# A change to a kernel

A Trainium2 kernel in raw Bass. Each change is traced through the code before it is run; then its result is given, and at the end why.

## The inputs

From the reference program:

~~~python
kernel_name = 'mk_gnn_resnorm_d1_gnn_r32_1c1727'
_drawn_inputs = setup_inputs
def setup_inputs(seed: int=0):
    np.random.seed(seed)
    _w = jnp.asarray
    def _rec_inputs():
        import jax
        import jax.numpy as jnp
        _gk = jax.random.key(seed)
        x = -0.001812 + 1 * jax.random.normal(jax.random.fold_in(_gk, 1), (3125, 32), jnp.float32)
        _s = jax.random.randint(jax.random.fold_in(_gk, 2), (25000,), 0, 3125, jnp.int32)
        _d = jax.random.randint(jax.random.fold_in(_gk, 3), (25000,), 0, 3125, jnp.int32)
        _loop = jnp.arange(3125, dtype=jnp.int32)
        src = jnp.concatenate([_s, _d, _loop])
        dst = jnp.concatenate([_d, _s, _loop])
        _o = jnp.argsort(dst, stable=True)
        src = src[_o]
        dst = dst[_o]
        edge_attr_10 = jax.random.uniform(jax.random.fold_in(_gk, 12), (53125, 10), jnp.float32, 0.0, 0.999998)
        edge_attr_3 = 0.00158508 + 0.999651 * jax.random.normal(jax.random.fold_in(_gk, 13), (53125, 3), jnp.float32)
        edge_weight = jax.random.uniform(jax.random.fold_in(_gk, 14), (53125,), jnp.float32, 0.0, 0.999997)
        return (x, src, dst, edge_attr_10, edge_attr_3, edge_weight)
    x, src, dst, edge_attr_10, edge_attr_3, edge_weight = _rec_inputs()
    def _L0_gnn_setup():
        import jax, jax.numpy as jnp
        import numpy as np
        SQRT3 = 3.0 ** 0.5
        def _mlp(emb, w1, w2):
            h = jax.nn.relu(emb @ w1 / jnp.sqrt(jnp.float32(w1.shape[0])))
            return h @ w2 / jnp.sqrt(jnp.float32(w2.shape[0]))
        key = jax.random.key(seed)
        ks = jax.random.split(key, 10)
        N, E = (10000, 5000)
        x = jax.random.normal(ks[0], (N, 32), jnp.float32)
        edge_src = jax.random.randint(ks[1], (E,), 0, N)
        edge_dst = jax.random.randint(ks[2], (E,), 0, N)
        edge_vec = jax.random.normal(ks[3], (E, 3), jnp.float32)
        emb = jax.random.uniform(ks[4], (E, 10), jnp.float32)
        norm = jax.random.uniform(ks[5], (E,), jnp.float32)
        fc1_w1 = jax.random.normal(ks[6], (10, 16), jnp.float32)
        fc1_w2 = jax.random.normal(ks[7], (16, 512), jnp.float32)
        fc2_w1 = jax.random.normal(ks[8], (10, 16), jnp.float32)
        fc2_w2 = jax.random.normal(ks[9], (16, 384), jnp.float32)
        return dict(x=x, edge_src=edge_src, edge_dst=edge_dst, edge_vec=edge_vec, emb=emb, norm=norm, num_nodes=N, fc1_w1=fc1_w1, fc1_w2=fc1_w2, fc2_w1=fc2_w1, fc2_w2=fc2_w2)
    _L0_gnn_all = _L0_gnn_setup()
    _L0_gnn_in = {k: v for k, v in _L0_gnn_all.items() if k in ('fc1_w1', 'fc1_w2', 'fc2_w1', 'fc2_w2')}
    del _L0_gnn_all
    return {'x': x, 'src': src, 'dst': dst, 'edge_attr_10': edge_attr_10, 'edge_attr_3': edge_attr_3, 'edge_weight': edge_weight, 'L0_gnn_fc1_w1': _L0_gnn_in['fc1_w1'], 'L0_gnn_fc1_w2': _L0_gnn_in['fc1_w2'], 'L0_gnn_fc2_w1': _L0_gnn_in['fc2_w1'], 'L0_gnn_fc2_w2': _L0_gnn_in['fc2_w2']}
def setup_inputs(seed=0):
    import zlib
    import numpy as np
    out = dict(_drawn_inputs(seed))
    spreads = {}
    factors = {}
    for name, (base, spread) in spreads.items():
        noise = np.random.default_rng([zlib.crc32(name.encode()), seed]).standard_normal(out[name].shape)
        drawn = base * np.exp(spread * noise) if base else spread * noise
        out[name] = jnp.asarray(drawn.astype(out[name].dtype))
    for name, factor in factors.items():
        out[name] = (out[name] * factor).astype(out[name].dtype)
    return out
~~~

## The kernel

This version passes the check below. Parts that the changes do not touch are left out, as marked.

~~~python
import math
from contextlib import ExitStack
import concourse.bass as bass
from concourse import mybir
F32 = mybir.dt.float32
BF16 = mybir.dt.bfloat16
I32 = mybir.dt.int32
ALU = mybir.AluOpType
ACT = mybir.ActivationFunctionType
AX = mybir.AxisListType
N = 3125
E = 53125
D = 32
TE = 128
T = 4
BE = TE * T
NB = -(-E // BE)
EP = NB * BE
TILES = NB * T
WIN = 42
PARTS = 3
WK = PARTS * WIN
OH = 10
P = 125
NT = N // P
OC = 40
CHUNK = 32 * NT
HALVES = ((0, 13), (13, NT))
SQRT3 = math.sqrt(3.0)
EPS = 1e-5
def program(nc, xp, xt, src_t, dst_t, base_t, bases_row, emb, vec_t, wgt, w1rep, w2a, w2b, out):
    ctx = ExitStack()
    with ctx:
        def sb(name, shape, dt=F32):
            return ctx.enter_context(nc.sbuf_tensor(name, shape, dt))
        def sem(name):
            return ctx.enter_context(nc.semaphore(name))
# ... lines 38 to 41 left out
        iota = sb("iota", [128, P])
        rank_i = sb("rank_i", [128, PARTS, WIN], I32)
        rank = sb("rank", [128, WK], BF16)
        strip_sum = sb("strip_sum", [128, D])
        sel_w = sb("sel_w", [128, 8])
        rep_m = sb("rep_m", [128, 16, 8])
        w_first = sb("w_first", [42, 128])
        w_f = sb("w_f", [128, 128])
        w_z = sb("w_z", [128, 2, D])
        no_rows = sb("no_rows", [WIN, PARTS, D], BF16)
        src_i = sb("src_i", [128, TILES], I32)
        dst_i = sb("dst_i", [128, TILES], I32)
        dst_f = sb("dst_f", [128, TILES])
        base_i = sb("base_i", [128, NB], I32)
        base_f = sb("base_f", [128, NB])
        bases = sb("bases", [1, NB], I32)
        place = sb("place", [128, TILES], BF16)
        wgt_s = sb("wgt_s", [128, TILES])
        r4 = sb("r4", [128, TILES, 4])
        ext = sb("ext", [128, 1])
        misfits = sb("misfits", [1, 1], I32)
        x_dram = nc.dram_tensor("x_dram", (PARTS, N + WIN, D), BF16, kind="Internal").ap()
        xs_r = [sb(f"xs{n}", [128, T, D]) for n in range(4)]
        window_r = [sb(f"window{n}", [WK, D], BF16) for n in range(3)]
        oh_r = [sb(f"oh{n}", [128, T, WK], BF16) for n in range(OH)]
        oht_r = [sb(f"oht{n}", [WK, BE], BF16) for n in range(2)]
        emb_r = [sb(f"emb{n}", [42, BE]) for n in range(3)]
        fe_r = [sb(f"fe{n}", [128, T, 4, 32]) for n in range(2)]
        along = sb("along", [128, T, 3, 16])
        pair = sb("pair", [128, T, 16])
        f_r = [sb(f"f{n}", [128, BE]) for n in range(2)]
        h1_r = [sb(f"h1_{n}", [128, BE]) for n in range(2)]
        h2_r = [sb(f"h2_{n}", [128, BE]) for n in range(3)]
        p_s = sb("p_s", [128, 4, BE])
        z_s = sb("z_s", [128, 4, BE])
        u_r = [sb(f"u{n}", [128, BE]) for n in range(2)]
        m1 = sb("m1", [128, T, 4, 16])
        m2 = sb("m2", [128, T, 2, 16])
# ... lines 80 to 83 left out
        acc = sb("acc", [128, 4 * CHUNK])
        eo_all = sb("eo_all", [128, NB, T, OC])
        late = eo_all[:].rearrange("p b t c -> p (b t c)")
        at = [20 * T * OC]
        def early(rows, size):
            first = at[0]
            at[0] += size
            assert at[0] <= NB * T * OC
            return late[0:rows, first:first + size]
        xt_s = early(P, NT * D).rearrange("p (m c) -> p m c", m=NT)
        x_rest = early(P, NT * D).rearrange("p (m c) -> p m c", m=NT)
        x_part = early(P, PARTS * NT * D // 2).bitcast(BF16).rearrange("p (n m c) -> p n m c", n=PARTS, m=NT)
        vt = early(128, 3 * TILES).rearrange("p (e k) -> p e k", k=3)
        n2_t = early(128, TILES)
        nrm_t = early(128, TILES)
        inv_t = early(128, TILES)
        tmp_t = early(128, TILES)
        place_f = early(128, TILES)
        bad = early(128, TILES)
        w2a_s = early(128, 2 * 128).rearrange("p (n c) -> p n c", n=2)
        xd = sb("xd", [128, T, D])
        dst_w = sb("dst_w", [128, T])
        eo_s = z_s[:, 0, 0:T * D].rearrange("p (t d) -> p t d", t=T)
        oh_w = z_s[:, 1:3, :].rearrange("p a e -> p (a e)")[:, 0:T * P].rearrange("p (t m) -> p t m", t=T)
        centre = sb("centre", [128, D])
        xt_n = sb("xt_n", [128, CHUNK])
# ... lines 110 to 112 left out
        ps = ctx.enter_context(nc.psum_tensor("ps", [128, 8, 512], F32))
        f_ps = ps[:, 4, :]
        s2_ps = ps[:, 5, :]
        h1_ps = ps[:, 5, :]
        rows_ps = ps[:, 4, 0:T * D].rearrange("p (t d) -> p t d", t=T)
        h2_ps = ps[:, 7, :]
        node_ps = ps[:, 6, 0:WIN]
        oht_ps = ps[0:WK, 6, :].bitcast(BF16)[:, 0:BE]
        e_ps = ps[:, 7, :].rearrange("p (t g c) -> p t g c", t=T, g=4)
        src_loaded = sem("src_loaded")
# ... lines 123 to 126 left out
        weights_loaded = sem("weights_loaded")
# ... lines 128 to 141 left out
        x_stored = sem("x_stored")
        weights_ready = sem("weights_ready")
        place_ready = sem("place_ready")
        r4_ready = sem("r4_ready")
        gathered = [sem(f"gathered{n}") for n in range(4)]
        rows_final = sem("rows_final")
        dst_gathered = sem("dst_gathered")
        window_loaded = [sem(f"window_loaded{n}") for n in range(3)]
        emb_loaded = [sem(f"emb_loaded{n}") for n in range(3)]
        oh_made = sem("oh_made")
        oht_turned = sem("oht_turned")
        oht_copied = sem("oht_copied")
        rows_done = sem("rows_done")
        rows_copied = sem("rows_copied")
        fe_copied = sem("fe_copied")
        fe_step = sem("fe_step")
# ... lines 158 to 160 left out
        f_copied = sem("f_copied")
        h1_done = sem("h1_done")
        h2_done = sem("h2_done")
        h1_ready = sem("h1_ready")
        h2_ready = sem("h2_ready")
# ... lines 166 to 196 left out
        def real(m):
            return 0 <= m < NB
        STEPS = range(-5, NB + 3)
        @block.sync
        def _(sp):
            def load_window(m):
                if m >= 3:
                    sp.wait_ge(rows_done, m - 2)
                base = sp.value_load(bases[0:1, m:m + 1], min_val=0, max_val=N - 1)
                sp.dma_start(window_r[m % 3][:], x_dram[:, bass.ds(base, WIN), :]).then_inc(window_loaded[m % 3], 16)
            def load_emb(m):
                if m >= 3:
                    sp.wait_ge(h2_done, m - 2)
                for first in (0, 32):
                    sp.dma_start(emb_r[m % 3][first:first + 10], emb[:, m * BE:m * BE + BE]).then_inc(emb_loaded[m % 3], 16)
            sp.dma_start(src_i[:], src_t).then_inc(src_loaded, 16)
            sp.dma_start(xt_s, xp.rearrange("(p m) c -> p m c", p=P)).then_inc(xt_loaded, 16)
            sp.dma_start(dst_i[:], dst_t).then_inc(dst_loaded, 16)
            sp.dma_start(base_i[:], base_t).then_inc(dst_loaded, 16)
            sp.dma_start(bases[:], bases_row).then_inc(bases_loaded, 16)
            load_emb(0)
            load_emb(1)
            load_emb(2)
            sp.wait_ge(zeroed, 1)
            sp.dma_start(x_dram[:, N:N + WIN, :].rearrange("n m c -> m n c"), no_rows[:]).then_inc(x_stored, 16)
            for n in range(PARTS):
                sp.wait_ge(x_part_ready, n + 1)
                sp.dma_start(x_dram[n, 0:N, :].rearrange("(p m) c -> p m c", p=P), x_part[:, n, :, :]).then_inc(x_stored, 16)
            sp.wait_ge(bases_loaded, 16)
            sp.wait_ge(x_stored, 64)
            for m in range(3):
                load_window(m)
            for i in STEPS:
                if real(i + 5) and i + 5 >= 3:
                    load_window(i + 5)
                if real(i + 3) and i + 3 >= 3:
                    load_emb(i + 3)
            for n, (first, end) in enumerate(HALVES):
                sp.wait_ge(y_ready, n + 1)
                sp.dma_start(out.rearrange("(p m) d -> p m d", p=P)[:, first:end, :], yn[0:P, first:end, :]).then_inc(stored, 16)
            sp.wait_ge(stored, 32)
        @block.gpsimd
        def _(pool):
            def gather(m, first, end):
                n = m % 4
                if first == 0 and m >= 4:
                    pool.wait_ge(fe_copied, m - 3)
                for t in range(first, end):
                    nc.gpsimd.indirect_dma_start(
                        xs_r[n][:, t, :], None, xp, bass.IndirectOffsetOnAxis(src_i[:, m * T + t:m * T + t + 1], axis=0)
                    ).then_inc(gathered[n], 16)
            def rows_at_destinations(m):
                if m >= 1:
                    pool.wait_ge(rows_final, m)
                for t in range(T):
                    nc.gpsimd.indirect_dma_start(
                        xd[:, t, :], None, xp, bass.IndirectOffsetOnAxis(dst_i[:, m * T + t:m * T + t + 1], axis=0)
                    ).then_inc(dst_gathered, 16)
                pool.wait_ge(dst_gathered, 16 * T * (m + 1))
                pool.wait_ge(rows_copied, m + 1)
                nc.gpsimd.tensor_copy(fe_r[m % 2][:, :, :, 8:16],
                                      xd[:].rearrange("p t (g u) -> p t g u", u=8)).then_inc(rows_final, 1)
            def directions(m):
                fe = fe_r[m % 2]
                r = r4[:, T * m:T * m + T, 1:4].unsqueeze(3).to_broadcast([128, T, 3, 16])
                pool.wait_ge(fe_copied, m + 1)
                pool.wait_ge(rows_copied, m + 1)
                pool.wait_ge(rows_final, m + 1)
                if m >= 1:
                    pool.wait_ge(along_done, m)
                nc.gpsimd.tensor_tensor(along[:], fe[:, :, 1:4, 0:16], r, ALU.mult).then_inc(fe_step, 1)
                nc.gpsimd.tensor_tensor(fe[:, :, 1:4, 16:32], fe[:, :, 0:1, 0:16].to_broadcast([128, T, 3, 16]), r,
                                        ALU.mult).then_inc(directed, 1)
                pool.wait_ge(fe_step, 2 * m + 1)
                nc.gpsimd.tensor_tensor(pair[:], along[:, :, 0, :], along[:, :, 1, :], ALU.add).then_inc(fe_step, 1)
                pool.wait_ge(fe_step, 2 * m + 2)
                nc.gpsimd.tensor_tensor(fe[:, :, 0, 16:32], pair[:], along[:, :, 2, :], ALU.add).then_inc(along_done, 1)
            nc.gpsimd.memset(no_rows[:], 0.0).then_inc(zeroed, 1)
            nc.gpsimd.memset(ones[:], 1.0).then_inc(pool_consts, 1)
            nc.gpsimd.memset(ident[:], 0.0).then_inc(pool_consts, 1)
            nc.gpsimd.iota(iota_i[:], pattern=[[1, P]], base=0, channel_multiplier=0).then_inc(pool_consts, 1)
            nc.gpsimd.iota(rank_i[:], pattern=[[0, PARTS], [1, WIN]], base=0, channel_multiplier=0).then_inc(pool_consts, 1)
            pool.wait_ge(pool_consts, 4)
            nc.gpsimd.affine_select(out=ident[:], in_=ident[:], compare_op=ALU.not_equal, fill=1.0, base=0,
                                    pattern=[[-1, 128]], channel_multiplier=1).then_inc(pool_consts, 1)
            for n in range(2):
                of = xt_s if n == 0 else x_rest
                pool.wait_ge(x_part_ready, n + 1)
                nc.gpsimd.tensor_tensor(x_rest, of, x_part[:, n, :, :], ALU.subtract).then_inc(x_rest_ready, 1)
            pool.wait_ge(src_loaded, 16)
            gather(0, 0, T)
            gather(1, 0, T)
            nc.gpsimd.memset(acc[:], 0.0).then_inc(acc_zeroed, 1)
            pool.wait_ge(r4_ready, 1)
            pool.wait_ge(misfits_ready, 1)
            flag = pool.value_load(misfits[0:1, 0:1], min_val=0, max_val=EP)
            with pool.If(flag):
                for i in STEPS:
                    if real(i + 5) and i + 5 >= 2:
                        gather(i + 5, 0, T)
                    if real(i + 3):
                        rows_at_destinations(i + 3)
                        directions(i + 3)
            with pool.Else():
                pool.sem_inc(rows_final, NB)
                for i in STEPS:
                    if real(i + 5) and i + 5 >= 2:
                        gather(i + 5, 0, 3)
                    if real(i + 3):
                        directions(i + 3)
                    if real(i + 5) and i + 5 >= 2:
                        gather(i + 5, 3, T)
        @block.scalar
        def _(act):
            def tanhs(k):
                act.wait_ge(gsc_done, k + 1)
                nc.scalar.activation(eo_all[:, k, :, 0:16], gsc[:], ACT.Tanh).then_inc(tanh_done, 1)
            def copy_oht(m):
                act.wait_ge(oht_turned, m + 1)
                if m >= 2:
                    act.wait_ge(rows_done, m - 1)
                nc.scalar.copy(oht_r[m % 2][:], oht_ps).then_inc(oht_copied, 1)
            def copy_f(m):
                act.wait_ge(f_turned, m + 1)
                if m >= 2:
                    act.wait_ge(g_done, m - 1)
                nc.scalar.copy(f_r[m % 2][:], f_ps).then_inc(f_copied, 1)
            def copy_u(k):
                act.wait_ge(s2_done, k + 1)
                if k >= 2:
                    act.wait_ge(tr_done, k - 1)
                nc.scalar.copy(u_r[k % 2][:], s2_ps).then_inc(u_ready, 1)
            def copy_sources(m):
                act.wait_ge(gathered[m % 4], 16 * T * (m // 4 + 1))
                if m >= 2:
                    act.wait_ge(f_turned, m - 1)
                nc.scalar.copy(fe_r[m % 2][:, :, :, 0:8], xs_r[m % 4][:].rearrange("p t (g u) -> p t g u", u=8)
                               ).then_inc(fe_copied, 1)
            def copy_rows(m):
                act.wait_ge(rows_done, m + 1)
                if m >= 2:
                    act.wait_ge(f_turned, m - 1)
                nc.scalar.copy(fe_r[m % 2][:, :, :, 8:16], rows_ps.rearrange("p t (g u) -> p t g u", u=8)
                               ).then_inc(rows_copied, 1)
            def copy_one_hot(k):
                act.wait_ge(oh_made, k + 1)
                if k >= 2:
                    act.wait_ge(node_done, k - 1)
                nc.scalar.copy(ohs_r[k % 2][:], oh_r[k % OH][:, :, 0:WIN]).then_inc(ohs_ready, 1)
            def hidden(m):
                act.wait_ge(h1_done, m + 1)
                if m >= 2:
                    act.wait_ge(p_done, 2 * (m - 1))
                nc.scalar.activation(h1_r[m % 2][:], h1_ps, ACT.Relu, scale=1.0 / math.sqrt(10.0)).then_inc(h1_ready, 1)
                act.wait_ge(h2_done, m + 1)
                if m >= 3:
                    act.wait_ge(z_done, 2 * (m - 2))
                nc.scalar.activation(h2_r[m % 3][:], h2_ps, ACT.Relu, scale=1.0 / math.sqrt(10.0)).then_inc(h2_ready, 1)
            act.dma_start(vt, vec_t).then_inc(vect_loaded, 16)
            act.dma_start(w_first[:], w1rep).then_inc(weights_loaded, 16)
            act.dma_start(w2a_s, w2a).then_inc(weights_loaded, 16)
            act.dma_start(w_z[:].rearrange("p n c -> p (n c)"), w2b).then_inc(weights_loaded, 16)
            act.dma_start(wgt_s[:], wgt).then_inc(wgt_loaded, 16)
            act.dma_start(xt_n[:], xt).then_inc(nodes_loaded, 16)
            for n in range(PARTS):
                if n == 0:
                    act.wait_ge(xt_loaded, 16)
                else:
                    act.wait_ge(x_rest_ready, n)
                nc.scalar.copy(x_part[:, n, :, :], xt_s if n == 0 else x_rest).then_inc(x_part_ready, 1)
            act.wait_ge(n2_ready, 1)
            nc.scalar.activation(nrm_t, n2_t, ACT.Sqrt).then_inc(norm_ready, 1)
            for i in STEPS:
                if real(i - 1):
                    copy_u(i - 1)
                if real(i - 2):
                    copy_one_hot(i - 2)
# ... lines 374 to 379 left out
                if real(i + 2):
                    copy_f(i + 2)
                if real(i + 1):
                    hidden(i + 1)
                if real(i + 3):
                    copy_rows(i + 3)
            for n, (first, end) in enumerate(HALVES):
                act.wait_ge(nodes_turned, n + 1)
                nc.scalar.activation(sq[:, first:end, :], yn[:, first:end, :], ACT.Square).then_inc(squared, 1)
            act.wait_ge(var_ready, 1)
            nc.scalar.activation(st[:, 2, :], st[:, 1, :], ACT.Sqrt).then_inc(std_ready, 1)
        @block.vector
        def _(dve):
            setup = [0]
            def link(ins):
                setup[0] += 1
                ins.then_inc(setup_step, 1)
                dve.wait_ge(setup_step, setup[0])
            def one_hot(m):
                if m >= OH:
                    dve.wait_ge(oht_turned, m - OH + 1)
                    dve.wait_ge(ohs_ready, m - OH + 1)
                nc.vector.tensor_tensor(oh_r[m % OH][:], rank[:].unsqueeze(1).to_broadcast([128, T, WK]),
                                        place[:, T * m:T * m + T].unsqueeze(2).to_broadcast([128, T, WK]),
                                        ALU.is_equal).then_inc(oh_made, 1)
            dve.wait_ge(vect_loaded, 16)
            link(nc.vector.tensor_tensor(r4[:, :, 1:4], vt, vt, ALU.mult))
            nc.vector.tensor_reduce(n2_t, r4[:, :, 1:4], AX.X, ALU.add).then_inc(n2_ready, 1)
            dve.wait_ge(dst_loaded, 32)
# ... lines 409 to 415 left out
            nc.vector.tensor_copy(place[:], place_f).then_inc(place_ready, 1)
            link(nc.vector.tensor_scalar(bad, place_f, float(WIN), None, ALU.is_ge))
            link(nc.vector.scalar_tensor_tensor(out=bad, in0=place_f, scalar=0.0, in1=bad, op0=ALU.is_lt, op1=ALU.add))
            nc.vector.tensor_reduce(ext[:], bad, AX.X, ALU.add).then_inc(misfit_parts, 1)
            dve.wait_ge(norm_ready, 1)
            link(nc.vector.reciprocal(inv_t, nrm_t))
            link(nc.vector.tensor_tensor(tmp_t, n2_t, inv_t, ALU.mult))
            link(nc.vector.tensor_tensor(tmp_t, tmp_t, inv_t, ALU.mult))
            link(nc.vector.tensor_scalar(tmp_t, tmp_t, -0.5, 1.5, ALU.mult, ALU.add))
            link(nc.vector.tensor_tensor(inv_t, inv_t, tmp_t, ALU.mult))
            link(nc.vector.memset(r4[:, :, 0:1], 1.0))
            nc.vector.tensor_tensor(r4[:, :, 1:4], vt, inv_t.unsqueeze(2).to_broadcast([128, TILES, 3]),
                                    ALU.mult).then_inc(r4_ready, 1)
            dve.wait_ge(misfit_sum, 1)
            nc.vector.tensor_copy(misfits[:], ps[0:1, 7, 0:1]).then_inc(misfits_ready, 1)
            nc.vector.tensor_copy(iota[:], iota_i[:]).then_inc(consts_ready, 1)
            link(nc.vector.tensor_reduce(strip_sum[:], ident[:].rearrange("p (g c) -> p c g", g=4), AX.X, ALU.add))
            nc.vector.tensor_scalar(centre[:], strip_sum[:], -1.0 / D, None, ALU.add).then_inc(consts_ready, 1)
            link(nc.vector.tensor_reduce(sel_w[:], ident[:].rearrange("p (j c) -> p c j", j=16), AX.X, ALU.add))
            nc.vector.tensor_copy(rep_m[:], sel_w[:].unsqueeze(1).to_broadcast([128, 16, 8])).then_inc(consts_ready, 1)
            c1, c2 = 0.25 / math.sqrt(32.0), 1.0 / 16.0
            dve.wait_ge(weights_loaded, 48)
            link(nc.vector.tensor_scalar(w_f[:], w2a_s[:, 1, :], c1 * SQRT3, None, ALU.mult))
            nc.vector.scalar_tensor_tensor(out=w_f[:], in0=w2a_s[:, 0, :], scalar=c1, in1=w_f[:], op0=ALU.mult,
                                           op1=ALU.add).then_inc(weights_ready, 1)
            link(nc.vector.tensor_scalar(w_z[:], w_z[:], c2, None, ALU.mult))
            nc.vector.tensor_scalar(w_z[:, 0, 16:24], w_z[:, 0, 16:24], SQRT3, None, ALU.mult).then_inc(weights_ready, 1)
            def products(m, a):
                h1 = h1_r[m % 2][:].unsqueeze(1).to_broadcast([128, 2, BE])
                if a == 0:
                    dve.wait_ge(g_done, m + 1)
                    dve.wait_ge(h1_ready, m + 1)
                    if m >= 1:
                        dve.wait_ge(rep_done, 2 * m)
                nc.vector.tensor_tensor(p_s[:, a:a + 2, :], ps[:, a:a + 2, :], h1, ALU.mult).then_inc(p_done, 1)
            def accumulate(k):
                base = dve.value_load(bases[0:1, k:k + 1], min_val=0, max_val=N - 1)
                dve.wait_ge(node_done, k + 1)
                if k >= 1:
                    dve.wait_ge(acc_done, k)
                nodes = acc[:, bass.ds(base, WIN)]
                nc.vector.tensor_tensor(nodes, nodes, node_ps, ALU.add).then_inc(acc_done, 1)
            def outputs(k):
                gates = eo_all[:, k, :, 0:16]
                dve.wait_ge(tanh_done, k + 1)
                nc.vector.tensor_tensor(gates, gates, wgt_s[:, T * k:T * k + T].unsqueeze(2).to_broadcast([128, T, 16]),
                                        ALU.mult).then_inc(weighed, 1)
                dve.wait_ge(e_free, k + 1)
                dve.wait_ge(weighed, k + 1)
                nc.vector.tensor_tensor(eo_all[:, k, :, 16:OC].rearrange("p t (u k) -> p t k u", k=3), m5[:],
                                        eo_all[:, k, :, 0:8].unsqueeze(2).to_broadcast([128, T, 3, 8]),
                                        ALU.mult).then_inc(eo_done, 1)
            def products2(k, a):
                h2 = h2_r[k % 3][:].unsqueeze(1).to_broadcast([128, 2, BE])
                dve.wait_ge(rep_done, 2 * k + 1 + a // 2)
                if a == 0:
                    dve.wait_ge(h2_ready, k + 1)
                    if k >= 1:
                        dve.wait_ge(s2_done, k)
                nc.vector.tensor_tensor(z_s[:, a:a + 2, :], ps[:, a:a + 2, :], h2, ALU.mult).then_inc(z_done, 1)
# ... lines 476 to 520 left out
            with dve.If(flag):
                dve.wait_ge(acc_done, NB)
                nc.vector.memset(acc[:], 0.0).then_inc(fb_step, 1)
                dve.wait_ge(fb_step, 1)
# ... lines 525 to 540 left out
            with dve.Else():
                dve.wait_ge(acc_done, NB)
                nc.vector.engine_nop().then_inc(sums_ready, 1)
            turned = [0]
            def chain(ins):
                turned[0] += 1
                ins.then_inc(ln_step, 1)
                dve.wait_ge(ln_step, turned[0])
# ... lines 549 to 573 left out
        def _(pe):
            def turn_one_hot(m):
                pe.wait_ge(oh_made, m + 1)
                if m >= 1:
                    pe.wait_ge(oht_copied, m)
                if m >= 7:
                    pe.wait_ge(acc_done, m - 6)
                for t in range(T):
                    last = nc.tensor.transpose(oht_ps[:, TE * t:TE * t + TE], oh_r[m % OH][:, t, :], ident_h[:])
                last.then_inc(oht_turned, 1)
            def turn_features(m):
                pe.wait_ge(fe_copied, m + 1)
                pe.wait_ge(rows_copied, m + 1)
                pe.wait_ge(rows_final, m + 1)
                pe.wait_ge(directed, m + 1)
                pe.wait_ge(along_done, m + 1)
                if m >= 1:
                    pe.wait_ge(f_copied, m)
                for t in range(T):
                    last = nc.tensor.transpose(f_ps[:, TE * t:TE * t + TE],
                                               fe_r[m % 2][:, t].rearrange("p g c -> p (g c)"), ident[:])
                last.then_inc(f_turned, 1)
            def sum_2(k):
                pe.wait_ge(z_done, 2 * (k + 1))
                pe.wait_ge(h1_ready, min(k + 2, NB))
                for g in range(4):
                    last = nc.tensor.matmul(s2_ps[32 * g:32 * g + 32], w_z[:, min(g, 1), :], z_s[:, g, :],
                                            start=True, stop=True)
                last.then_inc(s2_done, 1)
            def over_nodes(k):
                pe.wait_ge(eo_done, k + 1)
                pe.wait_ge(ohs_ready, k + 1)
                pe.wait_ge(oht_copied, min(k + 7, NB))
                if k >= 1:
                    pe.wait_ge(acc_done, k)
                for t in range(T):
                    last = nc.tensor.matmul(node_ps[32 * t:32 * t + 32], eo_all[:, k, t, 8:OC], ohs_r[k % 2][:, t, :],
                                            start=True, stop=True)
                last.then_inc(node_done, 1)
            def repeat(k):
                for g in range(4):
                    if g % 2 == 0:
                        pe.wait_ge(p_done, 2 * k + 1 + g // 2)
                    last = nc.tensor.matmul(ps[:, g, :], rep_m[:].rearrange("p j c -> p (j c)"), p_s[:, g, :],
                                            start=True, stop=True)
                    if g % 2 == 1:
                        last.then_inc(rep_done, 1)
            def rows(m):
                pe.wait_ge(window_loaded[m % 3], 16 * (m // 3 + 1))
                pe.wait_ge(oht_copied, m + 1)
                if m >= 1:
                    pe.wait_ge(rows_copied, m)
                    pe.wait_ge(f_copied, m)
                for t in range(T):
                    last = nc.tensor.matmul(rows_ps[:, t, :], oht_r[m % 2][:, TE * t:TE * t + TE], window_r[m % 3][:],
                                            start=True, stop=True)
                last.then_inc(rows_done, 1)
            def turn(k):
                pe.wait_ge(u_ready, k + 1)
                pe.wait_ge(h2_ready, min(k + 3, NB))
                if k >= 1:
                    pe.wait_ge(e_free, k)
                    pe.wait_ge(fin_step, 2 * k)
                for t in range(T):
                    last = nc.tensor.transpose(ps[:, 7, TE * t:TE * t + TE], u_r[k % 2][:, TE * t:TE * t + TE], ident[:])
                last.then_inc(tr_done, 1)
            def hidden(m):
                pe.wait_ge(emb_loaded[m % 3], 32 * (m // 3 + 1))
                if m >= 1:
                    pe.wait_ge(h1_ready, m)
                    pe.wait_ge(h2_ready, m)
                if m >= 2:
                    pe.wait_ge(u_ready, m - 1)
                if m >= 3:
                    pe.wait_ge(e_free, m - 2)
                    pe.wait_ge(fin_step, 2 * m - 5)
                nc.tensor.matmul(h1_ps, w_first[0:10], emb_r[m % 3][0:10], start=True, stop=True).then_inc(h1_done, 1)
                nc.tensor.matmul(h2_ps, w_first[32:42], emb_r[m % 3][32:42], start=True, stop=True).then_inc(h2_done, 1)
            def first_layer(m):
                pe.wait_ge(f_copied, m + 1)
                if m >= 1:
                    pe.wait_ge(z_done, 2 * m)
                for g in range(4):
                    last = nc.tensor.matmul(ps[:, g, :], w_f[32 * g:32 * g + 32], f_r[m % 2][32 * g:32 * g + 32],
                                            start=True, stop=True)
                last.then_inc(g_done, 1)
            pe.wait_ge(pool_consts, 5)
            pe.wait_ge(misfit_parts, 1)
            nc.tensor.matmul(ps[0:1, 7, 0:1], ext[:], ones[:], start=True, stop=True).then_inc(misfit_sum, 1)
            pe.wait_ge(setup_step, 3)
            pe.wait_ge(misfits_ready, 1)
            pe.wait_ge(weights_ready, 2)
            pe.wait_ge(consts_ready, 3)
            for i in STEPS:
                if real(i - 2):
                    turn(i - 2)
                if real(i - 3):
                    over_nodes(i - 3)
                if real(i - 1):
                    sum_2(i - 1)
                if real(i):
                    repeat(i)
                if real(i + 4):
                    turn_one_hot(i + 4)
# ... lines 678 to 681 left out
                if real(i + 3):
                    rows(i + 3)
                if real(i + 1):
                    first_layer(i + 1)
# ... lines 686 to 702 left out
            for h in range(2):
                for g in range(4):
                    first = g * CHUNK + h * CHUNK // 2
                    last = nc.tensor.matmul(ps[32 * g:32 * g + 32, 2 + h, 0:CHUNK // 2], centre[:],
                                            acc[:, first:first + CHUNK // 2], start=False, stop=True)
            last.then_inc(nodes_summed, 1)
def kernel(x, src, dst, edge_attr_10, edge_attr_3, edge_weight,
           L0_gnn_fc1_w1, L0_gnn_fc1_w2, L0_gnn_fc2_w1, L0_gnn_fc2_w2):
    import numpy as np
    import concourse.bacc as bacc
    from concourse.bass_utils import run_bass_kernel_spmd
    nc = bacc.Bacc("TRN2", target_bir_lowering=False, num_devices=1)
    def padded(a, fill):
        a = np.asarray(a)
        tail = np.empty((EP - E,) + a.shape[1:], a.dtype)
        tail[:] = fill
        return np.concatenate([a, tail])
    def by_tile(a):
        return a.reshape((TILES, TE) + a.shape[1:]).swapaxes(0, 1)
    x, src, dst = (np.asarray(a) for a in (x, src, dst))
    w11, w12, w21, w22 = (np.asarray(a) for a in (L0_gnn_fc1_w1, L0_gnn_fc1_w2, L0_gnn_fc2_w1, L0_gnn_fc2_w2))
    s, v = x[:, 0:8], x[:, 8:].reshape(N, 8, 3)
    xp = np.concatenate([s, v[:, :, 0], v[:, :, 1], v[:, :, 2]], axis=1)
    src_p, dst_p = padded(src, 0), padded(dst, dst[-1])
    vec_p, wgt_p = padded(edge_attr_3, 1.0), padded(edge_weight, 0.0)
    base = dst_p[::BE]
    w1rep = np.zeros((42, 128), w11.dtype)
    w1rep[0:10], w1rep[32:42] = np.repeat(w11, 8, axis=1), np.repeat(w21, 8, axis=1)
    kinds = w12.reshape(16, 4, 16, 8).transpose(1, 2, 0, 3).reshape(4, 16, 128)
    w2a = np.zeros((4, 2, 16, 2, 128), w12.dtype)
    w2a[0, 0, :, 0], w2a[0, 1, :, 0] = kinds[0], kinds[1]
    for g in range(1, 4):
        w2a[g, 0, :, 0], w2a[g, 1, :, 1] = kinds[3], kinds[2]
    second = w22.reshape(16, 6, 8, 8).transpose(1, 0, 2, 3).reshape(6, 128, 8)
    w2b = np.zeros((128, 2, 4, 8), w22.dtype)
    for n, kind in enumerate((2, 0, 4)):
        w2b[:, 0, n], w2b[:, 1, n] = second[kind], second[kind + 1]
    xt = np.zeros((4 * CHUNK, D), x.dtype)
    xt[0:N] = x
    given = {"xp": xp, "xt": xt.reshape(4, CHUNK, D).swapaxes(1, 2).reshape(128, CHUNK), "src_t": by_tile(src_p), "dst_t": by_tile(dst_p),
             "base_t": np.repeat(base[None], 128, axis=0), "bases_row": base[None],
             "emb": padded(edge_attr_10, 0.0).T, "vec_t": by_tile(vec_p), "wgt": by_tile(wgt_p),
             "w1rep": w1rep, "w2a": w2a.reshape(128, 2, 128), "w2b": w2b.reshape(128, 64)}
    arrays, args = {}, {}
    for name, a in given.items():
        a = np.ascontiguousarray(a)
        arrays[f"in_{name}"] = a
        args[name] = nc.dram_tensor(f"in_{name}", a.shape, mybir.dt.from_np(a.dtype), kind="ExternalInput").ap()
    args["out"] = nc.dram_tensor("out_y", (N, D), F32, kind="ExternalOutput").ap()
    program(nc, **args)
    r = run_bass_kernel_spmd(nc, [arrays], core_ids=[0])
    return r.results[0]["out_y"]
~~~

## The check

Each version is built for the chip and then run in the instruction-level simulator with its race detector on. The run must end, and the outputs must be finite and agree with the reference within bounds. A version can fail by a data race, a semaphore race, a deadlock, NaN or inf, wrong values, a read of memory that it has not written, or a refusal by the build. The simulator fills memory that was never written with NaN and refuses most reads of bytes that still belong to an earlier tile. The race detector takes semaphore waits and drains, with what follows from them, as order. Queue order serves between TensorE's matmuls and transposes, except in the row-tile case below; on another engine it does not order a compute instruction's write after an earlier compute instruction's read, whatever the distance. It also counts as data races, when nothing orders them, two engines on one PSUM bank and 32-partition quadrant, reads included; two matmuls from different row tiles of one tiling mode into one bank and quadrant; and two Pool instructions in which different Q7 cores both read or both write the same 16 partitions, the cores being counted from each operand's start partition. A wait on an engine's compute instruction covers its earlier compute instructions. Most reads of SBUF or PSUM bytes last written under another tensor's name are refused, padding included.

## Change 1, to the kernel above

~~~diff
--- before.py
+++ after.py
@@ -24,11 +24,14 @@
 P = 125
 NT = N // P
 OC = 40
+HID = 10
+SB = 12
+SUPERS = -(-NB // SB)
 CHUNK = 32 * NT
 HALVES = ((0, 13), (13, NT))
 SQRT3 = math.sqrt(3.0)
 EPS = 1e-5
-def program(nc, xp, xt, src_t, dst_t, base_t, bases_row, emb, vec_t, wgt, w1rep, w2a, w2b, out):
+def program(nc, xp, xt, src_t, dst_t, base_t, bases_row, emb, vec_t, wgt, w1, w2a, w2b, out):
     ctx = ExitStack()
     with ctx:
         def sb(name, shape, dt=F32):
@@ -45,7 +48,7 @@
         strip_sum = sb("strip_sum", [128, D])
         sel_w = sb("sel_w", [128, 8])
         rep_m = sb("rep_m", [128, 16, 8])
-        w_first = sb("w_first", [42, 128])
+        w_first = sb("w_first", [96, 2, 128], BF16)
         w_f = sb("w_f", [128, 128])
         w_z = sb("w_z", [128, 2, D])
         no_rows = sb("no_rows", [WIN, PARTS, D], BF16)
@@ -60,12 +63,16 @@
         r4 = sb("r4", [128, TILES, 4])
         ext = sb("ext", [128, 1])
         misfits = sb("misfits", [1, 1], I32)
+        e_dram = nc.dram_tensor("e_dram", (PARTS, NB * HID, BE), BF16, kind="Internal").ap()
         x_dram = nc.dram_tensor("x_dram", (PARTS, N + WIN, D), BF16, kind="Internal").ap()
         xs_r = [sb(f"xs{n}", [128, T, D]) for n in range(4)]
         window_r = [sb(f"window{n}", [WK, D], BF16) for n in range(3)]
         oh_r = [sb(f"oh{n}", [128, T, WK], BF16) for n in range(OH)]
         oht_r = [sb(f"oht{n}", [WK, BE], BF16) for n in range(2)]
-        emb_r = [sb(f"emb{n}", [42, BE]) for n in range(3)]
+        emb_r = [sb(f"emb{n}", [96, BE], BF16) for n in range(3)]
+        e_in = sb("e_in", [SB * HID, BE])
+        e_rest = sb("e_rest", [SB * HID, BE])
+        e_part = sb("e_part", [SB * HID, PARTS, BE], BF16)
         fe_r = [sb(f"fe{n}", [128, T, 4, 32]) for n in range(2)]
         along = sb("along", [128, T, 3, 16])
         pair = sb("pair", [128, T, 16])
@@ -100,6 +107,8 @@
         tmp_t = early(128, TILES)
         place_f = early(128, TILES)
         bad = early(128, TILES)
+        w1_s = early(96, 2 * 128).rearrange("p (n c) -> p n c", n=2)
+        w1_mid = early(96, 128).bitcast(BF16).rearrange("p (n c) -> p n c", n=2)
         w2a_s = early(128, 2 * 128).rearrange("p (n c) -> p n c", n=2)
         xd = sb("xd", [128, T, D])
         dst_w = sb("dst_w", [128, T])
@@ -148,6 +157,11 @@
         dst_gathered = sem("dst_gathered")
         window_loaded = [sem(f"window_loaded{n}") for n in range(3)]
         emb_loaded = [sem(f"emb_loaded{n}") for n in range(3)]
+        e_loaded = sem("e_loaded")
+        e_part_ready = sem("e_part_ready")
+        e_rest_ready = sem("e_rest_ready")
+        e_stored = sem("e_stored")
+        emb_zeroed = sem("emb_zeroed")
         oh_made = sem("oh_made")
         oht_turned = sem("oht_turned")
         oht_copied = sem("oht_copied")
@@ -205,18 +219,28 @@
                 base = sp.value_load(bases[0:1, m:m + 1], min_val=0, max_val=N - 1)
                 sp.dma_start(window_r[m % 3][:], x_dram[:, bass.ds(base, WIN), :]).then_inc(window_loaded[m % 3], 16)
             def load_emb(m):
+                sp.wait_ge(e_stored, 16 * (m // SB + 1))
                 if m >= 3:
                     sp.wait_ge(h2_done, m - 2)
-                for first in (0, 32):
-                    sp.dma_start(emb_r[m % 3][first:first + 10], emb[:, m * BE:m * BE + BE]).then_inc(emb_loaded[m % 3], 16)
+                for first in (0, 32, 64):
+                    sp.dma_start(emb_r[m % 3][first:first + PARTS * HID], e_dram[:, m * HID:m * HID + HID, :]
+                                 ).then_inc(emb_loaded[m % 3], 16)
+            def load_super(q):
+                rows = min(SB, NB - SB * q) * HID
+                if q >= 1:
+                    sp.wait_ge(e_part_ready, PARTS * q)
+                sp.dma_start(e_in[0:rows], emb[SB * HID * q:SB * HID * q + rows, :]).then_inc(e_loaded, 16)
+            def store_super(q):
+                rows = min(SB, NB - SB * q) * HID
+                sp.wait_ge(e_part_ready, PARTS * (q + 1))
+                sp.dma_start(e_dram[:, SB * HID * q:SB * HID * q + rows, :].rearrange("n r e -> r n e"), e_part[0:rows]
+                             ).then_inc(e_stored, 16)
             sp.dma_start(src_i[:], src_t).then_inc(src_loaded, 16)
             sp.dma_start(xt_s, xp.rearrange("(p m) c -> p m c", p=P)).then_inc(xt_loaded, 16)
             sp.dma_start(dst_i[:], dst_t).then_inc(dst_loaded, 16)
             sp.dma_start(base_i[:], base_t).then_inc(dst_loaded, 16)
             sp.dma_start(bases[:], bases_row).then_inc(bases_loaded, 16)
-            load_emb(0)
-            load_emb(1)
-            load_emb(2)
+            load_super(0)
             sp.wait_ge(zeroed, 1)
             sp.dma_start(x_dram[:, N:N + WIN, :].rearrange("n m c -> m n c"), no_rows[:]).then_inc(x_stored, 16)
             for n in range(PARTS):
@@ -226,9 +250,17 @@
             sp.wait_ge(x_stored, 64)
             for m in range(3):
                 load_window(m)
+            store_super(0)
+            sp.wait_ge(emb_zeroed, 3)
+            for m in range(3):
+                load_emb(m)
             for i in STEPS:
                 if real(i + 5) and i + 5 >= 3:
                     load_window(i + 5)
+                if i >= 1 and i % SB == 1 and i // SB + 1 < SUPERS:
+                    load_super(i // SB + 1)
+                if i >= 6 and i % SB == 6 and i // SB + 1 < SUPERS:
+                    store_super(i // SB + 1)
                 if real(i + 3) and i + 3 >= 3:
                     load_emb(i + 3)
             for n, (first, end) in enumerate(HALVES):
@@ -256,6 +288,20 @@
                 pool.wait_ge(rows_copied, m + 1)
                 nc.gpsimd.tensor_copy(fe_r[m % 2][:, :, :, 8:16],
                                       xd[:].rearrange("p t (g u) -> p t g u", u=8)).then_inc(rows_final, 1)
+            def rest_of_emb(q, n):
+                rows = min(SB, NB - SB * q) * HID
+                pool.wait_ge(e_part_ready, PARTS * q + n + 1)
+                if n == 0:
+                    nc.gpsimd.tensor_tensor(e_rest[0:rows], e_in[0:rows], e_part[0:rows, 0, :], ALU.subtract
+                                            ).then_inc(e_rest_ready, 1)
+                else:
+                    nc.gpsimd.tensor_tensor(e_part[0:rows, 2, :], e_rest[0:rows], e_part[0:rows, 1, :], ALU.subtract
+                                            ).then_inc(e_part_ready, 1)
+            def later_emb(i):
+                if i >= 3 and i % SB == 3 and i // SB + 1 < SUPERS:
+                    rest_of_emb(i // SB + 1, 0)
+                if i >= 4 and i % SB == 4 and i // SB + 1 < SUPERS:
+                    rest_of_emb(i // SB + 1, 1)
             def directions(m):
                 fe = fe_r[m % 2]
                 r = r4[:, T * m:T * m + T, 1:4].unsqueeze(3).to_broadcast([128, T, 3, 16])
@@ -283,6 +329,10 @@
                 of = xt_s if n == 0 else x_rest
                 pool.wait_ge(x_part_ready, n + 1)
                 nc.gpsimd.tensor_tensor(x_rest, of, x_part[:, n, :, :], ALU.subtract).then_inc(x_rest_ready, 1)
+            for n in range(3):
+                nc.gpsimd.memset(emb_r[n][:], 0.0).then_inc(emb_zeroed, 1)
+            rest_of_emb(0, 0)
+            rest_of_emb(0, 1)
             pool.wait_ge(src_loaded, 16)
             gather(0, 0, T)
             gather(1, 0, T)
@@ -297,6 +347,7 @@
                     if real(i + 3):
                         rows_at_destinations(i + 3)
                         directions(i + 3)
+                    later_emb(i)
             with pool.Else():
                 pool.sem_inc(rows_final, NB)
                 for i in STEPS:
@@ -304,6 +355,7 @@
                         gather(i + 5, 0, 3)
                     if real(i + 3):
                         directions(i + 3)
+                    later_emb(i)
                     if real(i + 5) and i + 5 >= 2:
                         gather(i + 5, 3, T)
         @block.scalar
@@ -352,12 +404,28 @@
                 if m >= 3:
                     act.wait_ge(z_done, 2 * (m - 2))
                 nc.scalar.activation(h2_r[m % 3][:], h2_ps, ACT.Relu, scale=1.0 / math.sqrt(10.0)).then_inc(h2_ready, 1)
+            def part_of_emb(q, n):
+                rows = min(SB, NB - SB * q) * HID
+                if n == 0:
+                    act.wait_ge(e_loaded, 16 * (q + 1))
+                    if q >= 1:
+                        act.wait_ge(e_stored, 16 * q)
+                else:
+                    act.wait_ge(e_rest_ready, q + 1)
+                nc.scalar.copy(e_part[0:rows, n, :], (e_in if n == 0 else e_rest)[0:rows]).then_inc(e_part_ready, 1)
+            def later_emb(i):
+                if i >= 3 and i % SB == 3 and i // SB + 1 < SUPERS:
+                    part_of_emb(i // SB + 1, 0)
+                if i >= 4 and i % SB == 4 and i // SB + 1 < SUPERS:
+                    part_of_emb(i // SB + 1, 1)
             act.dma_start(vt, vec_t).then_inc(vect_loaded, 16)
-            act.dma_start(w_first[:], w1rep).then_inc(weights_loaded, 16)
+            act.dma_start(w1_s, w1).then_inc(weights_loaded, 16)
             act.dma_start(w2a_s, w2a).then_inc(weights_loaded, 16)
             act.dma_start(w_z[:].rearrange("p n c -> p (n c)"), w2b).then_inc(weights_loaded, 16)
             act.dma_start(wgt_s[:], wgt).then_inc(wgt_loaded, 16)
             act.dma_start(xt_n[:], xt).then_inc(nodes_loaded, 16)
+            part_of_emb(0, 0)
+            part_of_emb(0, 1)
             for n in range(PARTS):
                 if n == 0:
                     act.wait_ge(xt_loaded, 16)
@@ -383,6 +451,7 @@
                     hidden(i + 1)
                 if real(i + 3):
                     copy_rows(i + 3)
+                later_emb(i)
             for n, (first, end) in enumerate(HALVES):
                 act.wait_ge(nodes_turned, n + 1)
                 nc.scalar.activation(sq[:, first:end, :], yn[:, first:end, :], ACT.Square).then_inc(squared, 1)
@@ -435,6 +504,11 @@
             nc.vector.tensor_copy(rep_m[:], sel_w[:].unsqueeze(1).to_broadcast([128, 16, 8])).then_inc(consts_ready, 1)
             c1, c2 = 0.25 / math.sqrt(32.0), 1.0 / 16.0
             dve.wait_ge(weights_loaded, 48)
+            link(nc.vector.tensor_copy(w_first[:], w1_s))
+            link(nc.vector.tensor_tensor(w1_s, w1_s, w_first[:], ALU.subtract))
+            link(nc.vector.tensor_copy(w1_mid, w1_s))
+            nc.vector.tensor_copy(w_first[32:64], w1_mid[32:64]).then_inc(weights_ready, 1)
+            nc.vector.tensor_tensor(w_first[64:96], w1_s[64:96], w1_mid[64:96], ALU.subtract).then_inc(weights_ready, 1)
             link(nc.vector.tensor_scalar(w_f[:], w2a_s[:, 1, :], c1 * SQRT3, None, ALU.mult))
             nc.vector.scalar_tensor_tensor(out=w_f[:], in0=w2a_s[:, 0, :], scalar=c1, in1=w_f[:], op0=ALU.mult,
                                            op1=ALU.add).then_inc(weights_ready, 1)
@@ -638,7 +712,7 @@
                     last = nc.tensor.transpose(ps[:, 7, TE * t:TE * t + TE], u_r[k % 2][:, TE * t:TE * t + TE], ident[:])
                 last.then_inc(tr_done, 1)
             def hidden(m):
-                pe.wait_ge(emb_loaded[m % 3], 32 * (m // 3 + 1))
+                pe.wait_ge(emb_loaded[m % 3], 48 * (m // 3 + 1))
                 if m >= 1:
                     pe.wait_ge(h1_ready, m)
                     pe.wait_ge(h2_ready, m)
@@ -647,8 +721,8 @@
                 if m >= 3:
                     pe.wait_ge(e_free, m - 2)
                     pe.wait_ge(fin_step, 2 * m - 5)
-                nc.tensor.matmul(h1_ps, w_first[0:10], emb_r[m % 3][0:10], start=True, stop=True).then_inc(h1_done, 1)
-                nc.tensor.matmul(h2_ps, w_first[32:42], emb_r[m % 3][32:42], start=True, stop=True).then_inc(h2_done, 1)
+                nc.tensor.matmul(h1_ps, w_first[:, 0, :], emb_r[m % 3][:], start=True, stop=True).then_inc(h1_done, 1)
+                nc.tensor.matmul(h2_ps, w_first[:, 1, :], emb_r[m % 3][:], start=True, stop=True).then_inc(h2_done, 1)
             def first_layer(m):
                 pe.wait_ge(f_copied, m + 1)
                 if m >= 1:
@@ -662,7 +736,7 @@
             nc.tensor.matmul(ps[0:1, 7, 0:1], ext[:], ones[:], start=True, stop=True).then_inc(misfit_sum, 1)
             pe.wait_ge(setup_step, 3)
             pe.wait_ge(misfits_ready, 1)
-            pe.wait_ge(weights_ready, 2)
+            pe.wait_ge(weights_ready, 4)
             pe.wait_ge(consts_ready, 3)
             for i in STEPS:
                 if real(i - 2):
@@ -726,8 +800,9 @@
     src_p, dst_p = padded(src, 0), padded(dst, dst[-1])
     vec_p, wgt_p = padded(edge_attr_3, 1.0), padded(edge_weight, 0.0)
     base = dst_p[::BE]
-    w1rep = np.zeros((42, 128), w11.dtype)
-    w1rep[0:10], w1rep[32:42] = np.repeat(w11, 8, axis=1), np.repeat(w21, 8, axis=1)
+    w1 = np.zeros((3, 32, 2, 128), w11.dtype)
+    w1[:, 0:PARTS * HID, 0] = np.tile(np.repeat(w11, 8, axis=1), (PARTS, 1))
+    w1[:, 0:PARTS * HID, 1] = np.tile(np.repeat(w21, 8, axis=1), (PARTS, 1))
     kinds = w12.reshape(16, 4, 16, 8).transpose(1, 2, 0, 3).reshape(4, 16, 128)
     w2a = np.zeros((4, 2, 16, 2, 128), w12.dtype)
     w2a[0, 0, :, 0], w2a[0, 1, :, 0] = kinds[0], kinds[1]
@@ -741,8 +816,8 @@
     xt[0:N] = x
     given = {"xp": xp, "xt": xt.reshape(4, CHUNK, D).swapaxes(1, 2).reshape(128, CHUNK), "src_t": by_tile(src_p), "dst_t": by_tile(dst_p),
              "base_t": np.repeat(base[None], 128, axis=0), "bases_row": base[None],
-             "emb": padded(edge_attr_10, 0.0).T, "vec_t": by_tile(vec_p), "wgt": by_tile(wgt_p),
-             "w1rep": w1rep, "w2a": w2a.reshape(128, 2, 128), "w2b": w2b.reshape(128, 64)}
+             "emb": padded(edge_attr_10, 0.0).reshape(NB, BE, HID).swapaxes(1, 2).reshape(NB * HID, BE), "vec_t": by_tile(vec_p), "wgt": by_tile(wgt_p),
+             "w1": w1.reshape(96, 2, 128), "w2a": w2a.reshape(128, 2, 128), "w2b": w2b.reshape(128, 64)}
     arrays, args = {}, {}
     for name, a in given.items():
         a = np.ascontiguousarray(a)
~~~

### Trace

1. Hunks in order.
   - Constants: `HID = 10`, `SB = 12`, `SUPERS`. With NB = 104, SUPERS = 9 and the last super holds 8 blocks (80 rows).
   - `w_first` becomes [96, 2, 128] BF16 and `emb_r` becomes [96, 512] BF16. New are `e_dram`, `e_in`, `e_rest`, `e_part`, and `w1_s` and `w1_mid` inside `eo_all`.
   - Five semaphores: `e_loaded`, `e_part_ready`, `e_rest_ready`, `e_stored`, `emb_zeroed`.
   - Sync queue: `load_super`, `store_super`, and `load_emb` from `e_dram` in three copies. The first three embedding loads move behind the windows.
   - Pool: `rest_of_emb`, `later_emb`, three memsets of `emb_r`, and the first super's subtractions after the `x_rest` loop.
   - Scalar: `part_of_emb`, `later_emb`, and the first super's copies before the `x_part` loop.
   - Vector: the split of `w_first` into three bf16 parts, with two more `weights_ready` increments.
   - TensorE: `hidden` contracts over 96 rows, with waits of 48 and `weights_ready` 4.
   - Host: `w1` and the layout of `emb`.

2. Space. The change adds `e_in` 2048 B, `e_rest` 2048 B and `e_part` 3072 B, while `emb_r` shrinks by 3072 B. `w_first` stays at 512 B (128 × 4 before, 256 × 2 after). Net growth is 4096 B per partition. The full total cannot be formed because some declarations are left out. In the early region the sizes are 800 + 800 + 1200 + 1248 + 6 × 416 + 256 + 128 + 256 = 7184 floats, which from 3200 ends at 10384. The assert limit is 104 × 160 = 16640, so it holds.

3. Is the weight split right and ordered? `link(nc.vector.tensor_copy(w_first[:], w1_s))` gives the high part on all 96 rows. The linked subtraction leaves the remainder in `w1_s`, and `w1_mid` takes its bf16. Rows 32:64 then take the middle part and rows 64:96 take remainder minus middle. The Trainium skill warns that Vector queue order alone does not make a read after a write safe; each dependent pair here has a `link` wait between. Both inputs of the last subtraction start at partition 64, in one quadrant. The increments are two for `w_first`, one for `w_f` and one for `w_z`, matching `pe.wait_ge(weights_ready, 4)`. The earlier `setup_step` count of 3 is unaffected, because the new links come later.

4. Are the 96 rows of the matmul all written? `w1` is zero in rows 30, 31 of each 32-row group. `emb_r` is cleared by Pool, the sync queue waits `emb_zeroed` 3, and the three copies write rows 0:30, 32:62 and 64:94. `emb_loaded` rises by 3 × 16 = 48 per trip, which is the new wait. Each group pairs one weight part with all three data parts, so the nine products sum to the full product. The 512 fp32 output columns fill one bank each, 5 and 7 as before. Nothing fails here.

5. DRAM layout. `emb` becomes (104, 512, 10), swapped to (104, 10, 512), flattened to (1040, 512). Super 8 covers rows 960 to 1040, in bounds. Block m reads rows 10m to 10m + 10 after `sp.wait_ge(e_stored, 16 * (m // SB + 1))`, which covers the store that wrote them.

6. The counts of the split chain for super q. Scalar part 0 makes `e_part_ready` 3q + 1. Pool waits for that and raises `e_rest_ready` to q + 1. Scalar part 1 waits for that and makes 3q + 2. Pool's second subtraction makes 3q + 3. `load_super(1)` waits for 3, so `e_in` is no longer read, and `part_of_emb(1, 0)` waits `e_stored` 16 before overwriting `e_part`. As a data chain it is ordered. It needs Scalar and Pool to alternate, so the queue positions at the start matter.

7. Startup on the Scalar queue, in issue order. After six DMA starts comes `part_of_emb(0, 0)`: it waits `e_loaded` 16, which `load_super(0)` supplies with no wait of its own. It copies and raises `e_part_ready` to 1. Next is `part_of_emb(0, 1)`, whose first line is `act.wait_ge(e_rest_ready, q + 1)`, so it needs 1. Only after that stands the loop with `nc.scalar.copy(x_part[:, n, :, :], ...).then_inc(x_part_ready, 1)`.

8. Startup on the Pool queue. The memsets, iotas and `affine_select` depend only on Pool. Next is `for n in range(2)` with `pool.wait_ge(x_part_ready, n + 1)`, so n = 0 needs `x_part_ready` 1. After this loop stand the `emb_r` memsets and then `rest_of_emb(0, 0)`, the instruction that raises `e_rest_ready`.

9. Does anything else break the circle? `e_rest_ready` is raised only in `rest_of_emb` with n = 0; its first call is the one behind the `x_rest` loop. `x_part_ready` is raised in the printed code only by the Scalar loop behind `part_of_emb(0, 1)`. Each engine's stream is taken in order, and a blocked wait holds what follows on that engine. Scalar therefore waits for Pool's `rest_of_emb(0, 0)`, while Pool waits for Scalar's first `x_part` copy. Both semaphores stay at 0 on every schedule, with real values `e_loaded` 16 and `e_part_ready` 1.

10. What follows from it. The sync queue stops at `sp.wait_ge(x_part_ready, 1)`. Vector stops no later than `norm_ready`, because the Sqrt stands behind the blocked Scalar wait. TensorE cannot pass `misfits_ready`, which is behind that Vector wait. No engine can advance.

11. Later supers, briefly. Load at i = 1, the copies and subtractions at i = 3 and 4, and the store at i = 6 precede the first load of block 12 at i = 9. Scalar and Pool take the two stages in the same step order. No further fault appears, and they are not reached.

12. Weighing. Weights, shapes, zero rows and buffer reuse close on printed lines. The one fault is the crossed startup order of steps 7 to 9: it is certain on every schedule and comes before any result is produced. No race or wrong value precedes it. The forecast is a deadlock between the Scalar wait on `e_rest_ready` and the Pool wait on `x_part_ready`.

Verdict before the run: it deadlocks (chance of passing: 2 in 100).

### Result

The version deadlocked.

~~~text
DeadlockException: Deadlock detected!
simulate(): machine quiescent with 35 timeline(s) still parked — deadlock:
  core 0 I-11477: parked on SemWait { wait: SyncWait { sync_type: semaphore, id: 117, ant_name: Some("norm_ready"), wait_mode: sem_ge_imm, wait_value: Some(1), wait_reg: None }, receive_overhead_ns: 7 }
  core 0 I-16697: parked on SemWait { wait: SyncWait { sync_type: semaphore, id: 115, ant_name: Some("misfits_ready"), wait_mode: sem_ge_imm, wait_value: Some(1), wait_reg: None }, receive_overhead_ns: 12 }
  core 0 I-2194: parked on SemWait { wait: SyncWait { sync_type: semaphore, id: 118, ant_name: Some("x_part_ready"), wait_mode: sem_ge_imm, wait_value: Some(1), wait_reg: None }, receive_overhead_ns: 35 }
[cut]
~~~

## Trying a fix

Steps 7 to 10 found this: `x_part_ready` 1 is the wait of Pool or sync, `norm_ready` 1 Vector's, `misfits_ready` 1 TensorE's; the `e_rest_ready` wait would lie past the cut. Scalar needs Pool's startup order; moving its two calls suffices and leaves the `x_part` exchange first on both engines.

~~~diff
--- before.py
+++ after.py
@@ -425,6 +425,4 @@
             act.dma_start(wgt_s[:], wgt).then_inc(wgt_loaded, 16)
             act.dma_start(xt_n[:], xt).then_inc(nodes_loaded, 16)
-            part_of_emb(0, 0)
-            part_of_emb(0, 1)
             for n in range(PARTS):
                 if n == 0:
@@ -433,4 +431,6 @@
                     act.wait_ge(x_rest_ready, n)
                 nc.scalar.copy(x_part[:, n, :, :], xt_s if n == 0 else x_rest).then_inc(x_part_ready, 1)
+            part_of_emb(0, 0)
+            part_of_emb(0, 1)
             act.wait_ge(n2_ready, 1)
             nc.scalar.activation(nrm_t, n2_t, ACT.Sqrt).then_inc(norm_ready, 1)
~~~

Scalar now raises `x_part_ready` to 3 against Pool's `x_rest_ready` 1 and 2. Then `e_part_ready` 1, `e_rest_ready` 1, and `e_part_ready` 2 and 3 alternate in Pool's order, and the Sqrt follows. No count or buffer changes. Later supers keep matching steps on both engines, and `e_stored` guards reuse of `e_part`. The remaining risk is a fault in the steady loop that the deadlock hid, partly in left-out lines; it looks small. Chance of passing: 88 in 100.

The patched version passed the check.

The run confirms that the crossed startup order of Scalar and Pool alone was the fault and that the version is sound in the simulator; the patched version was not run on a chip. The patch cures the fault and keeps the whole change. It gives up only Scalar's freedom to make the first embedding copy before the `x_part` copies. By the code, Pool's two startup `rest_of_emb` calls could instead move ahead of the `x_rest` loop; no run tested that.

## Why change 1 failed

The rule comes from the code: a blocked wait holds everything behind it in that engine's stream, so when each of two engines stands at a wait whose missing increment comes only from behind the other's wait, neither moves. The starting kernel has no `part_of_emb`; Scalar's first copy there waits only for `xt_loaded`. A chip would hang too: the Trainium skill's page on debugging hangs names an unsatisfiable set of semaphore waits as a cause.

The trace in hindsight. The forecast was right, by the real cause. Steps 7 to 9 decided it: the Scalar order, the Pool order, and the check that nothing else raises either semaphore. Step 10's waits on `norm_ready` and `misfits_ready` appear in the message, and so does a wait on `x_part_ready` 1, which the printed lines do not assign to sync or to Pool. Recounted and correct: 4096 B of net growth, 7184 floats ending at 10384, super 8 covering rows 960 to 1040, and six DMA starts before `part_of_emb(0, 0)`. The weight split of step 3, the layout of step 5 and the later supers of step 11 stand unchanged in the patched version, which settles them for the simulator. Step 2 left the full space total open because declarations are left out; the deadlock was met in simulation, so the build accepted it.

To carry over. When a second ping-pong chain between two engines is added beside an existing one, list both engines' waits and increments in issue order, startup included. Check that no two waits cross, each standing ahead of the only increment that can complete the other. An engine may wait in one chain ahead of its increment for the other chain as long as no wait of the other engine crosses it: in the patched version, Pool still waits for `x_part_ready` before it raises `e_rest_ready`.
